# A change to a kernel

A Trainium2 kernel in raw Bass. Each change is traced through the code before it is run; then its result is given, and at the end why.

## The inputs

From the reference program:

~~~python
kernel_name = 'mk_seq_postln_d1_jaxref_r4_906d6c'
~~~

The reference program's inputs, by name, type and shape:

~~~text
L0_attn_x: float32 [8, 512, 256]
L0_attn_W_in: float32 [256, 768]
L0_attn_b_in: float32 [768]
L0_attn_short_w: float32 [768, 3]
L0_attn_short_b: float32 [768]
L0_attn_W1: float32 [3, 64]
L0_attn_b1: float32 [64]
L0_attn_f1: float32 [64]
L0_attn_W2: float32 [64, 64]
L0_attn_b2: float32 [64]
L0_attn_f2: float32 [64]
L0_attn_W3: float32 [64, 256]
L0_attn_b3: float32 [256]
L0_attn_filter_bias: float32 [256]
L0_attn_W_out: float32 [256, 256]
L0_attn_b_out: float32 [256]
L0_ffn_gate_w: float32 [16, 256]
L0_ffn_w1: float32 [16, 128, 256]
L0_ffn_w3: float32 [16, 128, 256]
L0_ffn_w2: float32 [16, 256, 128]
L0_ffn_sw1: float32 [128, 256]
L0_ffn_sw3: float32 [128, 256]
L0_ffn_sw2: float32 [256, 128]
~~~

## The kernel

This version passes the check below. Parts that the changes do not touch are left out, as marked.

~~~python
from contextlib import ExitStack
import numpy as np
import concourse.bass as bass
from concourse import mybir
F32 = mybir.dt.float32
F32R = mybir.dt.float32r
I32 = mybir.dt.int32
U32 = mybir.dt.uint32
ALU = mybir.AluOpType
ACT = mybir.ActivationFunctionType
AXX = mybir.AxisListType.X
P = 128
B, L, D = 8, 512, 256
TT = L // P
DC = D // P
UC = 3 * DC
NF = L // 2 // P
HF = 64
E, TOPK, HID = 16, 4, 128
PARTS = TOPK + 1
NTOK = B * L
ROW = D + 2
UNROLL = 8
# ... lines 24 to 30 stand in the diff
NTILE = most_tiles(B)
# ... lines 32 to 40 stand in the diff
NROWS = E * REGION + SPARE * P
SEG = NCLASS * E
W13, W2 = E * DC * 2 * HID, E * D
NPART = 4
PART = W13 // NPART
LOW = 1024
GROUPS = (range(7), range(7, 13), range(13, TT * TOPK))
END_GROUPS = ((range(5), range(5, 10), range(10, TT * TOPK)), (range(7), range(7, 12), range(12, TT * TOPK)))
NPAD = (E + SPARE) * P
EPS = 1e-5
ROUND = 1.5 * 2.0 ** 23
PI2_HI, PI2_MID, PI2_LO = 6.28125, 0.0019350051879882812, 3.019916050561733e-07
PI_MAX = 3.1415925
def shape_constants():
    n = np.concatenate([np.arange(0, L, 2), np.arange(1, L, 2)])
    ang = np.pi * np.outer(n, 2 * np.arange(L // 2) + 1) / (2 * L)
    fwd = np.concatenate([np.cos(ang), -np.sin(ang)], 1)
    inv = np.concatenate([np.cos(ang.T), -np.sin(ang.T)], 0) / L
    t = np.arange(L, dtype=np.float32) / np.float32(L - 1)
    a = np.float32(2.0 * np.pi) * np.arange(L, dtype=np.float32) / np.float32(L)
    ph = np.float32(0.0001) * a
    pe = np.stack([t, np.cos(ph), -np.sin(ph)], 0).astype(np.float32)
    dmax, dmin = np.log(0.01) / 0.3, np.log(0.01) / 1.5
    deltas = np.abs(np.linspace(dmax, dmin, D).astype(np.float32))
    decay = np.exp(-t[:, None] * deltas[None, :]).astype(np.float32)
    p = np.arange(P)
    tri = (p[:, None] < p[None, :]).astype(np.float32)
    dest = (P * np.arange(TT)[None, :, None] + p[:, None, None]) * PARTS + np.arange(TOPK)[None, None, :]
    pad = np.zeros((NPAD, ROW), np.int32)
    pad[:, ROW - 1] = NTOK * PARTS + np.arange(NPAD)
    pos = np.stack([p, GTILE[0] + p], 1)
    step = np.where(np.arange(SEG) % E == E - 1, 1 - E, 1)
    step[-1] = 0
    tile_at = np.concatenate([pos, P * pos, np.tile(step, (P, 1))], 1)
    return {
        "c_fwd": fwd.astype(np.float32),
        "c_inv": inv.astype(np.float32),
        "c_pe": np.ascontiguousarray(pe[:, ::-1]),
        "c_decay": np.ascontiguousarray(decay[::-1][n]),
        "c_ident": np.eye(P, dtype=np.float32),
        "c_tri": tri,
        "c_eidx": np.tile(np.arange(E, dtype=np.float32), (P, 1)),
        "c_base": np.tile(REGION * np.arange(E, dtype=np.float32), (P, 1)),
        "c_dest": dest.reshape(P, TT * TOPK).astype(np.int32),
# ... lines 85 to 87 left out
def after(eng, sem, value):
    if not isinstance(value, int) or value > 0:
# ... lines 90 to 94 left out
def build(nc, io, out):
    ctx = ExitStack()
    with ctx:
# ... lines 98 to 117 left out
        dest = sb("dest", [P, TT * TOPK], I32)
# ... lines 119 to 135 left out
        row = sb("row", [P, TT, TOPK, ROW])
# ... lines 137 to 144 left out
        onehot = sb("onehot", [P, TT, TOPK, E])
        maskp = sb("maskp", [P, 2 * TT + 1, E])
        base = sb("base", [P, E])
        slot_e = sb("slot_e", [P, TT, E])
        slot_f = sb("slot_f", [P, TT * TOPK])
        slot = [sb(f"slot{q}", [P, TT * TOPK], U32) for q in range(2)]
# ... lines 151 to 162 left out
        cuts = sb("cuts", [P, NCLASS, E])
        edge = sb("edge", [P, NCLASS + 1, E])
# ... lines 165 to 173 left out
        tab_e = sb("tab_e", [1, 2 * AT_Y + NTILE + 2 * UNROLL], I32)
# ... lines 175 to 205 left out
        ty = sb("ty", [P, UNROLL, D])
# ... lines 207 to 212 left out
        row_last = sb("row_last", [P, TT, TOPK, ROW])
# ... lines 214 to 218 left out
        yb_end = [w13_hi[:, t * TOPK * D:(t + 1) * TOPK * D].bitcast(F32) for t in range(TT)]
# ... lines 220 to 240 left out
        scattered = sem("scattered")
        stored = [sem(f"stored{q}") for q in range(2)]
        cut_made, tabled, pad_made, padded, tab_made, tab_ready = (
            sem(n) for n in ("cut_made", "tabled", "pad_made", "padded", "tab_made", "tab_ready"))
# ... lines 245 to 250 left out
        res_out = [sem(f"res_out{u}") for u in range(UNROLL)]
# ... lines 252 to 258 left out
        TAB_AT = ((0, 3, 7, 11), (17, 21, 25, 29))
        ZEROED = 8 + UC
        BATCH_ROWS = 16 * TT * TOPK
# ... lines 262 to 264 left out
        SPREAD = E // UNROLL
        LAST_B = TURN_B + 1
        END_B = B - 1
        ACC_STORED = (B // 2, B // 2 - 1)
        END_HALF = TT // 2
        block = ctx.enter_context(nc.Block())
        def batches(eng, body, first=3, end=B - 1):
            for i in range(first):
                body(i, i % 2, i // 2)
            with eng.Fori((first + 1) // 2, (end + 1) // 2) as h:
                body(2 * h - 1, 1, h - 1)
                body(2 * h, 0, h)
            for i in range(end, B + 1):
                body(i, i % 2, i // 2)
        def in_tail(b):
            return isinstance(b, int) and b >= LAST_B
        def is_last(b):
            return isinstance(b, int) and b == END_B
        def on_pe(b, t):
            return in_tail(b) and t % 2 == 1
        def pe_sums(b, t):
            return 2 * (b - LAST_B) + (t + 1) // 2
        def dve_adds(b, t):
            if in_tail(b):
                return 12 * LAST_B + 6 * (b - LAST_B) + 3 * (t // 2)
            return 12 * b + 3 * t
        def is0(i):
            return isinstance(i, int) and i == 0
        def is1(i):
            return isinstance(i, int) and i == 1
        def has_next(i):
            return not (isinstance(i, int) and i >= B - 1)
        def two_next(i):
            return not (isinstance(i, int) and i >= B - 2)
        def is_end(i):
            return isinstance(i, int) and i == B - 1
        def has_this(i):
            return not (isinstance(i, int) and i == B)
        def x1_bank(i, c):
            return c if is_end(i) else 6 + c
        def zT_bank(i):
            return 4 if is0(i) else 6
# ... lines 307 to 317 stand in the diff
                    between(g)
            with eng.Fori(first // 2, (NSUM if last else NTURN) // 2) as h:
# ... lines 320 to 326 stand in the diff
                for u in range(2 * j, min(2 * j + 2, UNROLL)):
                    last(TURN_B, TURN_B % 2, TURN_B // 2, u)
            for u in range(UNROLL):
                last(LAST_B, LAST_B % 2, LAST_B // 2, u)
            end()
        def back(g, j, q, h, d):
            n = (d - j + PAIRS - 1) // PAIRS
            if n > 0:
                g, j, q, h = g - n, j - d + n * PAIRS, (q - n) % 2, h + (q - n) // 2 if (q - n) // 2 else h
            else:
                j = j - d
            if isinstance(g, int) and not 0 <= g < NTURN:
                return None
            return g, j, q, h, g * PAIRS + j
        @block.sync
        def _(sp):
            for dst, name in ((pe, "c_pe"), (fw1, "W1"), (fpar[:, :], "fpar")):
                sp.dma_start(dst, io[name]).then_inc(ld_net, 16)
            sp.dma_start(xT[:, :, :], io["xT"][0].rearrange("(c p) t -> p c t", p=P)).then_inc(ld_xT, 16)
            sp.dma_start(fw2, io["W2"]).then_inc(ld_net2, 16)
            sp.dma_start(fw3, io["W3b"]).then_inc(ld_decay, 16)
            sp.dma_start(ident[:, :], io["c_ident"]).then_inc(ld_ident, 16)
            sp.wait_ge(ld_xT, 16)
            sp.wait_ge(ld_win, 16)
            sp.dma_start(decay[:, :, :], io["c_decay"].rearrange("(t p) d -> p t d", p=P)).then_inc(ld_decay, 16)
            sp.dma_start(fwd[:, :, :], io["c_fwd"].rearrange("(t p) f -> p t f", p=P)).then_inc(ld_fwd, 16)
            sp.dma_start(inv[:, :, :], io["c_inv"].rearrange("(f p) t -> p f t", p=P)).then_inc(ld_inv, 16)
            sp.dma_start(xtok[:, :, :], io["x"][0].rearrange("(t p) d -> p t d", p=P)).then_inc(ld_xtok, 16)
            sp.dma_start(w_out[:, :, :], io["W_out"].rearrange("(c p) n -> p c n", p=P)).then_inc(ld_out, 16)
            sp.dma_start(bout[:, :], io["b_out"].partition_broadcast(P)).then_inc(ld_out, 16)
            sp.dma_start(gate[:, :, :], io["gate"].rearrange("(c p) n -> p c n", p=P)).then_inc(ld_ffn, 16)
            sp.dma_start(sw13[:, :, :], io["sw13"].rearrange("(c p) n -> p c n", p=P)).then_inc(ld_ffn, 16)
            sp.dma_start(sw2[:, :], io["sw2"]).then_inc(ld_ffn, 16)
            sp.dma_start(base[:, :], io["c_base"]).then_inc(ld_route, 16)
            for dst, name in ((tri, "c_tri"), (eidx, "c_eidx"), (base0, "c_base"), (dest, "c_dest"), (tile_at, "c_tile")):
                sp.dma_start(dst[:, :], io[name]).then_inc(ld_route, 16)
            def load_xT(i):
                sp.wait_ge(pe_u, UC * i)
                sp.dma_start(xT[:, :, :], io["xT"][i].rearrange("(c p) t -> p c t", p=P)).then_inc(ld_xT, 16)
            def table_row(g):
                sp.wait_ge(tab_made, g + 1)
                for n, (tab, at) in enumerate(((tab_row, 0), (tab_e, 2 * AT_Y))):
                    at += g * GTILE[0]
                    sp.dma_start(tab[0:1, at:at + GTILE[g]], tab_col[g][0:GTILE[g], n:n + 1]).then_inc(tab_ready, 16)
            def pad(e, at):
                sp.dma_start(rows_d[bass.ds(at, P), :].bitcast(I32), io["c_pad"][e * P:(e + 1) * P, :]).then_inc(padded, 16)
            def body(i, q, h):
                if two_next(i):
                    load_xT(i + 2)
                if isinstance(i, int) and i == 2:
                    sp.dma_start(rows_d[E * REGION:, :].bitcast(I32), io["c_pad"][E * P:, :]).then_inc(ld_dump, 16)
                if isinstance(i, int) and i == LAST_B + 1:
                    sp.wait_ge(dve_conv, 2 * VC * B)
                    sp.wait_ge(pool_conv, 2 * DC * B)
                    sp.wait_ge(pe_u, UC * B)
                    k = E // NPART
                    for n in range(NPART):
                        sp.dma_start(w13_lo[:, n * PART:(n + 1) * PART].bitcast(F32).rearrange("p (e c n) -> p e c n", e=k, c=DC),
                                     io["w13"][n * k:(n + 1) * k].rearrange("e (c p) n -> p e c n", p=P)).then_inc(ld_w13[n], 16)
                    sp.wait_ge(pe_fwd, 2 * NF * B)
                    sp.wait_ge(dve_Y, 2 * NF * B)
                    sp.dma_start(w2_lo[:, :].bitcast(F32).rearrange("p (e d) -> p e d", e=E),
                                 io["w2"].rearrange("e h d -> h e d")).then_inc(ld_w2, 16)
                    table_row(0)
                if has_next(i):
                    sp.wait_ge(dve_r, 2 * (i + 1))
                    sp.dma_start(xtok[:, :, :], io["x"][i + 1].rearrange("(t p) d -> p t d", p=P)
                                 ).then_inc(ld_xtok, 16)
            load_xT(1)
            batches(sp, body, 3, B - 3)
            sp.wait_ge(ld_dump, 16)
            sp.wait_ge(scattered, BATCH_ROWS * CUTS[0])
            sp.wait_ge(tab_ready, 32)
            sp.wait_ge(dve_r, 2 * B)
            first_row, pad_at, calls = [], [], []
            def turn(g, j, q, h):
# ... lines 403 to 411 stand in the diff
                after(sp, t_yc, 2 * (g * PAIRS + j + 1) - RING)
                for u in (2 * j, 2 * j + 1):
                    sp.dma_start(xt[:, q * UNROLL + u, :], rows_d[bass.ds(first_row[u], P), :]).then_inc(ld_xt[q * UNROLL + u], 16)
            def pads():
                sp.wait_ge(pad_made, 1)
                for half in range(SPREAD):
                    at = load_several(sp, pad_row[0:1, half * UNROLL:(half + 1) * UNROLL], UNROLL, f"pad{half}", NROWS - P)
# ... lines 419 to 438 stand in the diff
                if b:
                    sp.wait_ge(ln_bn, TT * (B + b - 1) + t + 1)
                at = (b * L + t * P) * PARTS
                sp.dma_start(yb[t], parts_d[at:at + P * PARTS, :].rearrange("(p k) d -> p (k d)", k=PARTS)).then_inc(ld_last[t], 16)
            def end():
                for n in range(UNROLL):
                    sp.wait_ge(res_out[n], 16 * NTURN)
                for t in range(TT):
                    at = (END_B * L + t * P) * PARTS
                    sp.dma_start(yb_end[t].rearrange("p (k d) -> p k d", k=TOPK),
                                 parts_d[at:at + P * PARTS, :].rearrange("(p k) d -> p k d", k=PARTS)[:, 0:TOPK, :]
                                 ).then_inc(end_ld[t], 16)
                sp.wait_ge(f_ob, 1)
# ... lines 452 to 458 stand in the diff
        @block.gpsimd
        def _(pool):
            def round_x(i):
                after(pool, pe_u, UC * i)
                pool.dma_start(xT_hi[:, :, :], io["xT"][i].rearrange("(c p) t -> p c t", p=P)).then_inc(ld_xhi, 16)
            def rest_x(i):
                pool.wait_ge(ld_xT, 16 * (i + 1))
                pool.wait_ge(ld_xhi, 16 * i)
                nc.gpsimd.tensor_tensor(out=xT_lo[:, :, :], in0=xT[:, :, :], in1=xT_hi[:, :, :].bitcast(F32),
                                        op=ALU.subtract).then_inc(pool_xlo, 1)
            def add_bias(i):
                pool.wait_ge(ld_xtok, 16 * (i + 1))
                nc.gpsimd.tensor_tensor(out=xtok[:, :, :], in0=xtok[:, :, :],
                                        in1=bout[:, :].unsqueeze(1).broadcast_to([P, TT, D]),
                                        op=ALU.add).then_inc(pool_xb, 1)
            def add_tap(i, q, c):
                pool.wait_ge(act_tap, 2 * DC * i + DC + c + 1)
                nc.gpsimd.tensor_tensor(out=x0[q][:, c, :], in0=x0[q][:, c, :], in1=prodA[:, c, :], op=ALU.add).then_inc(pool_conv, 1)
            def add_newest(i, q, c):
                pool.wait_ge(pool_conv, 2 * (DC * i + c) + 1)
                nc.gpsimd.tensor_tensor(out=x0[q][:, c, :], in0=x0[q][:, c, :], in1=up[VC + c][:, 2:], op=ALU.add).then_inc(pool_conv, 1)
            round_x(1)
            pool.wait_ge(dve_z, DC)
            for c in range(DC):
                add_tap(0, 0, c)
                add_newest(0, 0, c)
            rest_x(1)
            pool.wait_ge(ld_out, 32)
            add_bias(0)
            def body(i, q, h):
                if is0(i):
                    pool.dma_start(w13_hi[:, :].rearrange("p (e c n) -> p e c n", e=E, c=DC),
                                   io["w13"].rearrange("e (c p) n -> p e c n", p=P)).then_inc(ld_moe, 16)
                    pool.dma_start(w2_hi[:, :].rearrange("p (e d) -> p e d", e=E),
                                   io["w2"].rearrange("e h d -> h e d")).then_inc(ld_moe, 16)
                third = not (is0(i) or is1(i))
                if third:
                    pool.wait_ge(pe_x1T, DC * i)
                    scatters(i - 2, q, groups_of(i - 2)[1])
                if not has_this(i):
# ... lines 499 to 504 left out
                if not is0(i) and has_this(i):
# ... lines 506 to 508 left out
                if third and has_this(i):
# ... lines 510 to 518 left out
                if not is0(i):
                    pool.wait_ge(dve_slot, SLOT_N * i)
                    pool.wait_ge(dve_row, 3 * i)
                    if not (isinstance(i, int) and i >= B - 1):
# ... lines 523 to 525 left out
            def groups_of(b):
                return END_GROUPS[b - B + 2] if isinstance(b, int) and b >= B - 2 else GROUPS
            def scatters(b, q, group):
                for n in group:
                    if isinstance(b, int) and b >= B - 2 and n % TOPK == 0:
                        pool.wait_ge(act_row, TT * b + n // TOPK + 1)
                    scatter(n, q, row_of(b))
            def scatter(n, q, src):
                pool.indirect_dma_start(
                    out=rows_d, out_offset=bass.IndirectOffsetOnAxis(ap=slot[q][:, n:n + 1], axis=0),
                    in_=src[:, n // TOPK, n % TOPK, :], in_offset=None).then_inc(scattered, 16)
            batches(pool, body, 3, B - 3)
# ... lines 538 to 540 left out
            def behind(k, pairs):
                return min(k + pairs + 1, NTURN * PAIRS) if isinstance(k, int) else k + pairs + 1
            def turn(g, j, q, h):
                pair = back(g, j, q, h, AT_Y)
                if pair:
# ... lines 546 to 550 left out
                    for u in (2 * v, 2 * v + 1):
# ... lines 552 to 554 left out
                        pool.indirect_dma_start(
                            out=parts_d,
                            out_offset=bass.IndirectOffsetOnAxis(ap=goes[:, q_ * UNROLL + u:q_ * UNROLL + u + 1].bitcast(U32), axis=0),
                            in_=ty[:, u, :], in_offset=None
                        ).then_inc(res_out[u], 16)
            def last(b, q, h, u):
                if 0 < b <= TURN_B and u == 0:
                    pool.wait_ge(ln_var, B + b)
                    pool.wait_ge(act_x1, TT * (B + b - 1))
                    nc.gpsimd.tensor_tensor(out=rstd[:, :], in0=var[:, :], in1=mhalf[:, :], op=ALU.pow).then_inc(f_root, 1)
            def end():
                pass
            tiles(pool, turn, 2, None, last, end)
        @block.tensor
        def _(pe_e):
# ... lines 570 to 654 left out
            def body(i, q, h):
                if has_this(i):
# ... lines 657 to 664 left out
                if not is0(i):
                    transpose_x1(i, q)
                    if is_end(i):
                        gates(i)
                if has_this(i):
# ... lines 670 to 681 left out
                if is_end(i):
# ... lines 683 to 685 left out
                elif not has_this(i):
# ... lines 687 to 695 left out
                if has_this(i) and not is_end(i):
# ... lines 697 to 700 left out
            def transpose_x1(i, q):
                pe_e.wait_ge(act_x1, TT * i)
                if is_end(i):
                    pe_e.wait_ge(dve_acc, 2 * (i - 1))
                elif has_this(i):
# ... lines 706 to 747 left out
            batches(pe_e, body)
# ... lines 749 to 751 left out
            def products(parts, x, ps, first, last):
# ... lines 753 to 755 left out
                return te_.matmul(ps, x_lo, w_hi, start=False, stop=last)
            expert, calls = [], []
            def load_experts(g):
                calls.append(g)
                n = 2 * (PAIRS - AT_H + AT_Y)
                expert[:] = load_several(pe_e, tab_e[0:1, bass.ds(g * UNROLL, n)], n, f"expert{len(calls)}", E - 1)
            def turn(g, j, q, h):
# ... lines 763 to 765 left out
                if pair:
                    _, v, _, _, k = pair
                    if isinstance(k, int) and k == 0:
# ... lines 769 to 774 left out
                if pair:
                    _, v, _, _, k = pair
                    if isinstance(k, int) and k == 0:
# ... lines 778 to 788 left out
                    if isinstance(k, int) and k == 0:
                        shared_out(B, 6)
                pair = back(g, j, q, h, 0)
                if pair:
                    for a in range(2):
                        at = q * UNROLL + 2 * j + a
# ... lines 795 to 800 left out
                if pair:
                    _, v, _, _, k = pair
                    if isinstance(k, int) and k == 0:
# ... lines 804 to 813 left out
            def sum_one(b, t):
# ... lines 815 to 821 left out
                if is_last(b):
                    part = [yb_end[t][:, k * D:(k + 1) * D] for k in range(TOPK)] + [acc[:, t, :]]
# ... lines 824 to 826 left out
            def last(b, q, h, u):
                if in_tail(b) and u % 2 == 0 and on_pe(b, u // 2):
                    sum_one(b, u // 2)
            def end():
                sum_one(END_B, 1)
                sum_one(END_B, 3)
            tiles(pe_e, turn, 4, second_table, last, end)
        @block.scalar
        def _(act):
# ... lines 836 to 883 left out
            def store_acc(i, q):
                act.wait_ge(dve_acc, 2 * (i + 1))
                sc.dma_start(parts_d[bass.ds(i * L * PARTS, L * PARTS), :].rearrange("(t p k) d -> p t k d", p=P, k=PARTS)[:, :, TOPK, :],
# ... lines 887 to 901 left out
            def body(i, q, h):
                if has_this(i):
# ... lines 904 to 910 left out
                if not has_this(i):
                    fill_rows(i - 2, q, range(2))
                if has_this(i):
                    copy_even(i, 1, pe_fwd, act_even)
                if has_this(i) and not (is0(i) or is1(i)):
# ... lines 916 to 922 left out
                if not has_this(i):
# ... lines 924 to 930 left out
                if not has_this(i):
                    fill_rows(i - 2, q, range(3, TT))
                    fill_rows(i - 1, 1 - q)
                if not is0(i) and not is_end(i):
                    silu(i - 1)
                if not has_this(i):
# ... lines 937 to 939 left out
                if has_this(i):
# ... lines 941 to 948 left out
            def fill_rows(i, q, ts=range(TT)):
                if row_of(i) is row:
                    after(act, scattered, BATCH_ROWS * i)
                for t in ts:
                    sc.copy(row_of(i)[:, t, :, 0:D], x1[q][:, t:t + 1, :].broadcast_to([P, TOPK, D])).then_inc(act_row, 1)
            batches(act, body)
            def turn(g, j, q, h):
# ... lines 956 to 972 left out
                if pair:
                    g_, v, q_, _, k = pair
                    act.wait_ge(t_y, k + 1)
                    for u in (2 * v, 2 * v + 1):
                        after(act, res_out[u], 16 * g_)
                    at = q_ * UNROLL + 2 * v
                    sc.copy(goes[:, at:at + 2], xt[:, at:at + 2, D + 1].bitcast(I32)).then_inc(t_goes, 1)
                    for n, u in enumerate((2 * v, 2 * v + 1)):
                        sc.activation(ty[:, u, :], bank[6 + v % 2][:, n * D:(n + 1) * D], ACT.Identity,
                                      scale=xt[:, q_ * UNROLL + u, D:D + 1]).then_inc(t_yc, 1)
# ... lines 983 to 995 left out
            def last(b, q, h, u):
                t = u // 2
                if b > TURN_B and u == 0:
                    drain_root(b - 1)
                if in_tail(b) and u % 2 and on_pe(b, t):
                    copy_sum(b, q, t)
                if b:
                    if u in (5, 6):
                        finish(b - 1, 1 - q, h if q else h - 1, u - 5)
                    if u == 7:
                        store(b - 1, 1 - q)
# ... lines 1007 to 1013 left out
            def end():
# ... lines 1015 to 1034 left out
            tiles(act, turn, 2, None, last, end)
        @block.vector
        def _(dve):
# ... lines 1038 to 1042 left out
            ve.memset(cuts[:, :, :], 0.0).then_inc(zeroed, 1)
# ... lines 1044 to 1132 left out
                    dve.wait_ge(pool_conv, 2 * DC * (i + 1))
                def split(ap):
                    return ap.rearrange("p s (h d) -> p s h d", d=D)
                ve.tensor_tensor(prodA[:, :, :], V[:, :, :], spec[:, f, :, :], ALU.mult).then_inc(dve_mul, 1)
                ve.tensor_tensor(split(prodB[:, :, :]), split(V[:, :, :]), split(spec[:, f, :, :])[:, :, ::-1, :],
                                 ALU.mult).then_inc(dve_mul, 1)
                dve.wait_ge(dve_mul, n + 2)
                ve.tensor_tensor(V[:, :, 0:D], prodA[:, :, 0:D], prodA[:, :, D:], ALU.subtract).then_inc(dve_prod, 1)
                ve.tensor_tensor(V[:, :, D:], prodB[:, :, 0:D], prodB[:, :, D:], ALU.add).then_inc(dve_prod, 1)
                dve.wait_ge(dve_prod, n + 2)
                if f == 0:
                    after(dve, pe_y, DC * i)
                ve.tensor_tensor(Y[:, f, 0, :], V[:, 0, :], V[:, 1, :], ALU.add).then_inc(dve_Y, 1)
                ve.tensor_tensor(Y[:, f, 1, :], V[:, 0, :], V[:, 1, :], ALU.subtract).then_inc(dve_Y, 1)
            def body(i, q, h):
                if has_this(i):
                    for f in range(NF):
                        product(i, f)
                        if is_end(i) and f == 0:
                            logits(i)
                if has_next(i):
                    for n in range(VC):
                        conv(i + 1, n)
                    make_z(i + 1)
                if is_end(i):
                    top(i)
                if has_this(i):
                    after(dve, pe_o, 2 * i)
                    for c in range(DC):
                        dve.wait_ge(pe_y, DC * i + c + 1)
                        dve.wait_ge(pool_conv, 2 * DC * (i + 1))
                        ve.scalar_tensor_tensor(yx[:, c, :].rearrange("p (m s) -> p m s", s=2),
                                                bank[4 + c][:, :].rearrange("p (s m) -> p m s", s=2), f_bias[:, c:c + 1],
                                                x0[q][:, c, :].rearrange("p (m s) -> p m s", s=2),
                                                ALU.add, ALU.mult).then_inc(dve_y, 1)
                if is_end(i):
                    slots(i, q, h, 6)
                    residual(i)
                    norm_scales(i)
                    dve.wait_ge(ld_moe, 32)
# ... lines 1173 to 1179 stand in the diff
                    low13(2)
                    gated(i - 1)
                    logits(i, 4)
                    low13(3)
                    top(i)
                    add_shared(i - 1, 1 - q, h - 1 if q == 0 else h)
                    for n in range(4, 6):
                        low13(n)
                    slots(i, q, h, 5)
                    dve.wait_ge(dve_slot, SLOT_N * (i - 1) + 2)
                    ve.tensor_copy(pad_row[:, :], base[0:1, :]).then_inc(pad_made, 1)
                    end_rows(i - 1)
                    for n in range(6, W13 // LOW):
                        low13(n)
                    for n in range(W2 // LOW):
                        low2(n)
                    return
                if not is0(i):
                    logits(i)
                    top(i)
                    gated(i)
                residual(i)
                if not is0(i):
                    add_shared(i, q, h)
                norm_scales(i)
                if not is0(i):
                    slots(i, q, h, 6)
                    end_rows(i - 1)
            def low13(n):
                if n % (PART // LOW) == 0:
                    dve.wait_ge(ld_w13[n // (PART // LOW)], 16)
                at = slice(n * LOW, (n + 1) * LOW)
                ve.tensor_tensor(w13_lo[:, at], w13_lo[:, at].bitcast(F32), w13_hi[:, at].bitcast(F32),
                                 ALU.subtract).then_inc(lo_made, 1)
            def low2(n):
                if n == 0:
                    dve.wait_ge(ld_w2, 16)
                at = slice(n * LOW, (n + 1) * LOW)
                ve.tensor_tensor(w2_lo[:, at], w2_lo[:, at].bitcast(F32), w2_hi[:, at].bitcast(F32),
                                 ALU.subtract).then_inc(lo_made, 1)
            def logits(i, at=0):
# ... lines 1221 to 1224 left out
                ve.tensor_tensor(lg[:, :, :], lgt, lmax[:, :].unsqueeze(2).broadcast_to([P, TT, E]),
                                 ALU.subtract).then_inc(dve_lg, 1)
            def top(i):
                n0 = TOP_N * (i - 1)
                dve.wait_ge(act_exp, i)
                dve.sem_inc(dve_seen, 1)
                for t in range(TT):
                    ve.max(m8[:, t, :], ex[:, t, :]).then_inc(dve_top, 1)
                dve.wait_ge(dve_top, n0 + TT)
                ve.tensor_reduce(out=den[:, :], in_=m8[:, :, 0:TOPK], axis=AXX, op=ALU.add).then_inc(dve_top, 1)
                for t in range(TT):
                    ve.max_index(i8[:, t, :], m8[:, t, :], ex[:, t, :]).then_inc(dve_top, 1)
                dve.wait_ge(dve_top, n0 + 2 * TT + 1)
                ve.reciprocal(rden[:, :], den[:, :]).then_inc(dve_top, 1)
                ve.tensor_tensor(onehot[:, :, :, :],
                                 eidx[:, :].unsqueeze(1).unsqueeze(1).broadcast_to([P, TT, TOPK, E]),
                                 i8[:, :, 0:TOPK].unsqueeze(3).broadcast_to([P, TT, TOPK, E]),
                                 ALU.is_equal).then_inc(dve_top, 1)
                dve.wait_ge(dve_top, n0 + 2 * TT + 3)
                after(dve, pe_rank, i - 1)
                ve.tensor_reduce(out=maskp[:, TT:2 * TT, :], in_=onehot[:, :, :, :].rearrange("p t k e -> p t e k"),
                                 axis=AXX, op=ALU.add).then_inc(dve_top, 1)
            def gated(i):
                dve.wait_ge(act_silu, i)
                ve.tensor_tensor(aT[:, :], bank[3][:, :], aT[:, :], ALU.mult).then_inc(dve_aT, 1)
            def add_shared(i, q, h, at=0):
                after(dve, stored[q], 16 * h)
                for a in range(2):
                    dve.wait_ge(pe_sh, 2 * (i - 1) + a + 1)
                    ve.tensor_tensor(acc[:, 2 * a:2 * a + 2, :], bank[at + a][:, :].rearrange("p (t d) -> p t d", d=D),
                                     x1[1 - q][:, 2 * a:2 * a + 2, :], ALU.add).then_inc(dve_acc, 1)
            def slots(i, q, h, at):
                n0 = SLOT_N * (i - 1)
                rank = bank[at][:, 0:(TT + 1) * E].rearrange("p (t e) -> p t e", e=E)
                dve.wait_ge(pe_rank, i)
                ve.tensor_tensor(slot_e[:, :, :], rank[:, 0:TT, :], base[:, :].unsqueeze(1).broadcast_to([P, TT, E]),
                                 ALU.add).then_inc(dve_slot, 1)
                dve.wait_ge(dve_slot, n0 + 1)
                ve.tensor_tensor(base[:, :], base[:, :], rank[:, TT, :], ALU.add).then_inc(dve_slot, 1)
                ve.tensor_tensor(onehot[:, :, :, :], onehot[:, :, :, :],
                                 slot_e[:, :, :].unsqueeze(2).broadcast_to([P, TT, TOPK, E]), ALU.mult).then_inc(dve_slot, 1)
                dve.wait_ge(dve_slot, n0 + 3)
                ve.tensor_reduce(out=slot_f[:, :], in_=onehot[:, :, :, :].rearrange("p t k e -> p (t k) e"),
# ... lines 1268 to 1282 stand in the diff
                for a in range(2):
                    dve.wait_ge(pe_o, 2 * i + a + 1)
                    ve.tensor_tensor(r[:, 2 * a:2 * a + 2, :].rearrange("p t d -> p (t d)"), bank[4 + a][:, :],
                                     xtok[:, 2 * a:2 * a + 2, :].rearrange("p t d -> p (t d)"), ALU.add).then_inc(dve_r, 1)
                dve.wait_ge(dve_r, 2 * (i + 1))
                for t in range(TT):
                    norm_stats(r, t)
                norm_var(i)
            def end_rows(i):
                if row_of(i) is row:
                    after(dve, scattered, BATCH_ROWS * i)
                ve.tensor_tensor(row_of(i)[:, :, :, D], m8[:, :, 0:TOPK], rden[:, :].unsqueeze(2).broadcast_to([P, TT, TOPK]),
                                 ALU.mult).then_inc(dve_row, 1)
                ve.tensor_copy(row_of(i)[:, :, :, D + 1].bitcast(I32), dest[:, :].rearrange("p (t k) -> p t k", k=TOPK)
                               ).then_inc(dve_row, 1)
                dve.wait_ge(dve_row, 3 * i + 2)
                ve.tensor_scalar(dest[:, :], dest[:, :], L * PARTS, None, ALU.add).then_inc(dve_row, 1)
            def table(g, parts=range(4)):
                for part in parts:
                    steps = [TAB_AT[g][part]]
                    def step(ins):
                        steps[0] += 1
                        ins.then_inc(tabled, 1)
                        dve.wait_ge(tabled, steps[0])
                    if part == 0:
                        if g:
                            step(ve.tensor_copy(cuts[:, NCLASS - 1, :], base[:, :]))
                        step(ve.tensor_tensor(cnt[:, 0, :], cuts[:, 0, :], base0[:, :], ALU.subtract))
                        step(ve.scalar_tensor_tensor(cnt[:, 1:, :], cuts[:, 1:, :], float(P - 1),
                                                     base0[:, :].unsqueeze(1).broadcast_to([P, NCLASS - 1, E]),
                                                     ALU.add, ALU.subtract))
                        step(ve.tensor_copy(cnt_i, cnt))
                    if part == 1:
                        step(ve.tensor_scalar(cnt_i, cnt_i, P.bit_length() - 1, None, ALU.arith_shift_right))
                        step(ve.tensor_copy(edge[:, 1:, :], cnt_i))
                        step(ve.tensor_tensor(cnt, edge[:, 1:, :], edge[:, 0:NCLASS, :], ALU.subtract))
                        step(ve.tensor_tensor_scan(cend, ones[:, 0:SEG], cnt.rearrange("p k e -> p (k e)"), 0.0, ALU.mult, ALU.add))
                    if part == 2:
                        step(ve.tensor_tensor(cnt, edge[:, 1:, :], cend.rearrange("p (k e) -> p k e", e=E), ALU.subtract))
                        step(ve.scalar_tensor_tensor(cnt, cnt, float(P), base0[:, :].unsqueeze(1).broadcast_to([P, NCLASS, E]),
                                                     ALU.mult, ALU.add))
                        val, mv = cnt.rearrange("p k e -> p (k e)"), move
                        step(ve.tensor_tensor(mv[:, 0:SEG - 1], val[:, 1:SEG], val[:, 0:SEG - 1], ALU.subtract))
                        step(ve.tensor_scalar(mv[:, SEG - 1:SEG], edge[:, NCLASS, E - 1:E], float(-P), float(REGION), ALU.mult, ALU.add))
                    if part == 3:
                        step(ve.tensor_scalar(past[:, 0, :], cend, tile_at[:, g:g + 1], None, ALU.is_le))
                        step(ve.tensor_tensor(past[:, 1, :], past[:, 0, :], tile_at[:, 4:4 + SEG], ALU.mult))
                        step(ve.tensor_tensor(past[:, 0, :], past[:, 0, :], move, ALU.mult))
                        step(ve.tensor_reduce(out=tab_f, in_=past, axis=AXX, op=ALU.add))
                        step(ve.tensor_scalar(tab_col[g][:, 0:1], tab_f[:, 0:1], tile_at[:, 2 + g:3 + g], None, ALU.add))
                        step(ve.tensor_copy(tab_col[g][:, 1:2], tab_f[:, 1:2]))
                        ve.sem_inc(tab_made, 1)
            batches(dve, body)
            def turn(g, j, q, h):
                if isinstance(g, int) and g == 1:
                    table(1, (j,))
                pair = back(g, j, q, h, AT_A)
                if pair:
                    _, v, _, _, k = pair
                    dve.wait_ge(t_ahi, k + 1)
                    ve.tensor_tensor(taT_lo[:, v % 2, :, :].rearrange("p a t -> p (a t)"), bank[4 + v % 2][:, 0:2 * P],
                                     taT_hi[:, v % 2, :, :].rearrange("p a t -> p (a t)").bitcast(F32), ALU.subtract
                                     ).then_inc(t_alo, 1)
                pair = back(g, j, q, h, AT_H)
                if pair:
                    _, v, _, _, k = pair
                    dve.wait_ge(t_sl, k + 1)
                    ve.tensor_tensor(ta[:, v % 2, :, :], bank[2 + v % 2][:, :].rearrange("p (a n) -> p a n", a=2)[:, :, HID:],
                                     tsl[:, v % 2, :, :], ALU.mult).then_inc(t_a, 1)
                pair = back(g, j, q, h, 0)
                if pair:
                    _, v, _, _, k = pair
                    dve.wait_ge(t_xhi, k + 1)
                    ve.tensor_tensor(xtT_lo[:, v % 2, :, :, :].rearrange("p a c t -> p (a c t)"), bank[v % 2][:, :],
                                     xtT_hi[:, v % 2, :, :, :].rearrange("p a c t -> p (a c t)").bitcast(F32), ALU.subtract
                                     ).then_inc(t_xlo, 1)
                    if isinstance(k, int) and k == 1:
                        gated(B)
                    if isinstance(k, int) and k == 2:
                        add_shared(B, B % 2, B // 2, 6)
            def sum_parts(b, q, t, part):
                n = dve_adds(b, t)
                dst, src = s1[q][:, t, :], yb_end[t] if is_last(b) else yb[t]
                fifth = acc[:, t, :] if is_last(b) else src[:, TOPK * D:PARTS * D]
                if part == 0:
                    if is_last(b):
                        dve.wait_ge(end_ld[t], 16)
                    else:
                        dve.wait_ge(ld_last[t], 16 * (b + 1))
                    dve.wait_ge(act_x1, TT * (B + b - 1))
                    ve.tensor_tensor(src[:, 0:2 * D], src[:, 0:2 * D], src[:, 2 * D:4 * D], ALU.add).then_inc(f_add, 1)
                    dve.wait_ge(f_add, n + 1)
                    ve.tensor_tensor(dst, src[:, 0:D], src[:, D:2 * D], ALU.add).then_inc(f_add, 1)
                if part == 1:
                    dve.wait_ge(f_add, n + 2)
                    ve.tensor_tensor(dst, dst, fifth, ALU.add).then_inc(f_add, 1)
                    dve.wait_ge(f_add, n + 3)
# ... lines 1380 to 1383 left out
            def norm_end(b):
                if b < TURN_B:
                    dve.wait_ge(f_root, b + 1)
                else:
                    dve.wait_ge(drain_sd, b - TURN_B + 1)
                    ve.reciprocal(rstd[:, :], sd[:, :]).then_inc(drain_rstd, 1)
                    dve.wait_ge(drain_rstd, b - TURN_B + 1)
# ... lines 1391 to 1410 left out
            def last(b, q, h, u):
                if b and u == 0:
                    norm_var(B + b - 1)
                if b and u == 4:
                    norm_end(b - 1)
                if not on_pe(b, u // 2):
                    sum_parts(b, q, u // 2, u % 2)
                elif u % 2:
                    pe_stats(b, q, u // 2)
            def end():
# ... lines 1421 to 1436 left out
            tiles(dve, turn, 2, None, last, end)
# ... lines 1438 to 1471 left out
~~~

## The check

Each version is built for the chip and then run in the instruction-level simulator with its race detector on. The run must end, and the outputs must be finite and agree with the reference within bounds. A version can fail by a data race, a semaphore race, a deadlock, NaN or inf, wrong values, a read of memory that it has not written, or a refusal by the build. The simulator fills memory that was never written with NaN and refuses most reads of bytes that still belong to an earlier tile.

## Change 1, to the kernel above

~~~diff
--- before.py
+++ after.py
@@ -24,7 +24,7 @@
 AT_H, AT_A, AT_Y = 2, 4, 5
 PAIRS = UNROLL // 2
 RING = 2 * UNROLL
-CUTS = (2, 4, 6, 7)
+CUTS = (3, 5, 6, 7)
 NCLASS = len(CUTS) + 2
 def most_tiles(batches):
     return -(-((batches * L * TOPK + E * (P - 1)) // P) // UNROLL) * UNROLL
@@ -32,9 +32,10 @@
 NTURN, NTURN2 = NTILE // UNROLL, most_tiles(CUTS[-1]) // UNROLL
 SPLIT = 2
 TURN_B = B - 3
-NSUM = NTURN - SPLIT * TURN_B
+NSUM = NTURN - SPLIT * (TURN_B - 1)
+UNITS = UNROLL * TURN_B
 TFULL = (CUTS[0] * L * TOPK - E * (P - 1)) // P // UNROLL
-GTILE = [CUTS[-2] * L * TOPK // P // UNROLL * UNROLL]
+GTILE = [(B - 2) * L * TOPK // P // UNROLL * UNROLL]
 GTILE.append(NTILE - GTILE[0])
 SPARE = NTILE - B * L * TOPK // P
 REGION = B * L + P
@@ -307,11 +308,14 @@
         def row_of(i):
             return row_last if isinstance(i, int) and i == B - 1 else row
         def tiles(eng, turn, first, between=None, last=None, end=None):
-            def group(g, q, h, b=None):
+            def group(g, q, h, sums=False):
                 for j in range(PAIRS):
                     turn(g, j, q, h)
-                    if b is not None:
-                        last(b, b % 2, b // 2, (g - NSUM) % SPLIT * PAIRS + j)
+                    if sums:
+                        step, steps = (g - NSUM) * PAIRS + j, (NTURN - NSUM) * PAIRS
+                        for n in range(UNITS * step // steps, UNITS * (step + 1) // steps):
+                            b = n // UNROLL
+                            last(b, b % 2, b // 2, n % UNROLL)
             for g in range(first):
                 group(g, g % 2, g // 2)
                 if between:
@@ -320,7 +324,7 @@
                 group(2 * h, 0, h)
                 group(2 * h + 1, 1, h)
             for g in range(NSUM, NTURN):
-                group(g, g % 2, g // 2, (g - NSUM) // SPLIT)
+                group(g, g % 2, g // 2, True)
             for j in range(AT_Y):
                 g = NTURN + j // PAIRS
                 turn(g, j % PAIRS, g % 2, g // 2)
@@ -403,9 +407,6 @@
                 if not back(g, j, q, h, 0):
                     return
                 if j == 0:
-                    if isinstance(g, int) and g == TFULL:
-                        sp.wait_ge(scattered, BATCH_ROWS * B)
-                        sp.wait_ge(padded, 16 * E)
                     calls.append(g)
                     first_row[:] = load_several(sp, tab_row[0:1, bass.ds(g * UNROLL, UNROLL)], UNROLL,
                                                 f"row{len(calls)}", NROWS - P)
@@ -419,20 +420,22 @@
                     for u in range(UNROLL):
                         pad(half * UNROLL + u, at[u])
             def between(g):
+                if g == 1:
+                    pads()
+                if g == 2:
+                    table_row(1)
                 if g == TFULL - 1:
-                    pads()
-                if g == TFULL:
-                    table_row(1)
-                if g == TFULL + 1:
                     sp.wait_ge(tab_ready, 64)
+                    sp.wait_ge(scattered, BATCH_ROWS * B)
+                    sp.wait_ge(padded, 16 * E)
             def last(b, q, h, u):
                 if u == 1:
                     if b == 0:
                         for n in range(2):
                             sp.wait_ge(stored[n], 16 * ACC_STORED[n])
-                    if in_tail(b) or q == 0:
+                    if b in (0,) + CUTS:
                         for n in range(UNROLL):
-                            sp.wait_ge(res_out[n], 16 * (most_tiles(b + 1 if in_tail(b) else b + 2) // UNROLL))
+                            sp.wait_ge(res_out[n], 16 * (most_tiles(min(c for c in CUTS if c > b)) // UNROLL))
                 if u % 2:
                     load_part(b, u // 2)
             def load_part(b, t):
@@ -452,7 +455,7 @@
                 sp.wait_ge(act_x1, TT * 2 * B - 1)
                 sp.dma_start(out[END_B, L // 2:, :].rearrange("(t p) d -> p t d", p=P), ob[END_B % 2][:, END_HALF:, :]
                              ).then_inc(end_stored, 16)
-            tiles(sp, turn, 4, between, last, end)
+            tiles(sp, turn, TFULL, between, last, end)
             sp.wait_ge(stored[0], 16 * (ACC_STORED[0] + B // 2))
             sp.wait_ge(stored[1], 16 * (ACC_STORED[1] + B // 2))
             sp.wait_ge(end_stored, 16)
@@ -1173,7 +1176,7 @@
                     for n in range(2):
                         low13(n)
                     end_rows(i - 1)
-                    dve.wait_ge(cut_made, 3 * (B // 2 - 1) + 1)
+                    dve.wait_ge(cut_made, CUTS[-3] + 3)
                     table(0)
                     return
                 if not has_this(i):
@@ -1268,15 +1271,16 @@
                                  axis=AXX, op=ALU.add).then_inc(dve_slot, 1)
                 dve.wait_ge(dve_slot, n0 + 4)
                 ve.tensor_copy(slot[1 - q][:, :], slot_f[:, :]).then_inc(dve_slot, 1)
-                if q == 0 and has_this(i):
+                late = i - CUTS[-2] if isinstance(i, int) else -1
+                if q == 1 and late < 0:
                     ve.tensor_copy(cuts[:, 0:2, :], cuts[:, 2:3, :].broadcast_to([P, 2, E])).then_inc(cut_made, 1)
-                    dve.wait_ge(cut_made, 3 * h - 2)
-                    ve.tensor_copy(cuts[:, 2, :], cuts[:, 3, :]).then_inc(cut_made, 1)
-                    dve.wait_ge(cut_made, 3 * h - 1)
+                    dve.wait_ge(cut_made, 2 * h + 1)
                     dve.wait_ge(dve_slot, n0 + 2)
-                    ve.tensor_copy(cuts[:, 3:, :], base[:, :].unsqueeze(1).broadcast_to([P, NCLASS - 3, E])).then_inc(cut_made, 1)
-                if is_end(i):
-                    ve.tensor_copy(cuts[:, NCLASS - 2:, :], base[:, :].unsqueeze(1).broadcast_to([P, 2, E])).then_inc(cut_made, 1)
+                    ve.tensor_copy(cuts[:, 2:, :], base[:, :].unsqueeze(1).broadcast_to([P, NCLASS - 2, E])).then_inc(cut_made, 1)
+                if 0 <= late < 2:
+                    dve.wait_ge(cut_made, CUTS[-3] + 1 + late)
+                    ve.tensor_copy(cuts[:, 3 + late:, :], base[:, :].unsqueeze(1).broadcast_to([P, NCLASS - 3 - late, E])
+                                   ).then_inc(cut_made, 1)
             def residual(i):
                 after(dve, act_x1, TT * i)
                 dve.wait_ge(pool_xb, i + 1)
~~~

### Trace

1. Hunks in order.
 - `CUTS` goes from (2,4,6,7) to (3,5,6,7). It feeds `NCLASS`, `NTURN2`, `TFULL` and the `scattered` wait.
 - `NSUM` uses `TURN_B - 1`, `UNITS` is new, and `GTILE[0]` is written with `B - 2`.
 - `tiles`/`group` spread the `last` units over the closing turns by a fraction instead of one per step.
 - The call over `range(NSUM, NTURN)` passes `True`.
 - The sync `turn` loses its `scattered` and `padded` waits at `g == TFULL`.
 - The sync `between` takes constants 1 and 2 and receives those waits. The `res_out` wait in `last` is keyed on `CUTS`.
 - Sync `tiles` starts with `first = TFULL`.
 - The vector wait before `table(0)` becomes `CUTS[-3] + 3` on `cut_made`.
 - The vector `slots` code that writes `cuts` and increments `cut_made` is rewritten around `late`.

2. Constants. `most_tiles(b)` is (16b + 15) rounded up to a multiple of 8, so b = 8 gives 144 and `NTILE` = 144, `NTURN` = 18. `most_tiles(7)` = 128, so `NTURN2` stays 16. `TURN_B` = 5, `LAST_B` = 6. `NSUM` goes from 18 - 10 = 8 to 18 - 8 = 10. `UNITS` = 40. `TFULL` = (6144 - 2032) // 128 // 8 = 32 // 8 = 4, formerly 2. `GTILE[0]` = 6*2048/128 = 96 on both sides. `NCLASS` remains 6, so no buffer changes size.

3. Does the new `group` still issue every unit once? There are `steps` = 8*4 = 32 steps for 40 units. Step 0 issues n from 0 to 1, so unit 0. Step 3 issues range(3, 5), two units. Step 31 issues range(38, 40), two units. The ranges tile 0 to 39, so b runs 0 to 4 with u from 0 to 7 in order. This runs identically on every engine, and the tail from `TURN_B` follows as before. The coverage is complete.

4. Does the loop over `h` still meet its ends? `Fori(first // 2, NSUM // 2)` for the sync engine is Fori(2, 5), turns 4 to 9, and for the engines with `first` = 2 it is Fori(1, 5), turns 2 to 9. `NSUM` is even, so the static turns start at 10. No turn is skipped.

5. Does sync read rows too early? Turns 0 to 3 cover tiles 0 to 31. Class 0 holds at least (6144 - 16*127)/128 = 32.1, so 32 full tiles from three batches, and sync waits `scattered >= BATCH_ROWS * CUTS[0]` before the first. `between(3)` then waits for `tab_ready` 64, all of `scattered` and `16 * E` of `padded`, before turn 4. `pads()` runs at `between(1)` and `table_row(1)` at `between(2)`, as they did with `TFULL` = 2. The moved waits sit ahead of the first tile that needs them.

6. Does `res_out` wait enough? At b = 0 the minimum of `CUTS` above 0 is 3, and `most_tiles(3)` is 64, or 8 turns. This covers batches 0 to 2, and the next wait is at b = 3: `most_tiles(5)` = 96, 12 turns. Then b = 5 waits 14 and b = 6 waits 16. For b = 7, `b in (0,) + CUTS` holds, and `min(c for c in CUTS if c > b)` would be a `min` of an empty sequence. Does `last` ever receive b = 7? `tiles` calls it with b up to `LAST_B` = 6, so no; batch 7 is handled by `end()`. At b = 3, unit 25 is met at step 20, in turn 15, while 12 turns are required: those scatters trail their loads by `AT_Y` = 5 pairs, and turns up to 13 are already past that lag. This is satisfiable.

7. Now the vector `cuts` code. Which i values are Python integers on this engine? The call is `batches(dve, body)`, with defaults `first=3, end=B - 1`. So 0, 1, 2 are integers; `eng.Fori((3 + 1) // 2, (7 + 1) // 2)` runs h = 2, 3 and covers i = 3, 4, 5, 6 as `2 * h - 1` and `2 * h`, with h the loop variable; then `range(7, 9)` gives integers 7 and 8. Hence i = 6 is a runtime expression, not an `int`. The sync and Pool engines do use `batches(..., 3, B - 3)`, where 5 and 6 are integers, but the vector call is printed without those arguments.

8. Run `slots` with that. `late = i - CUTS[-2] if isinstance(i, int) else -1`, where `CUTS[-2]` = 6.
 - i = 1: q = 1, late = -5. The first copy makes `cut_made` 1, the wait is `2 * h + 1` = 1, and the second copy makes 2.
 - i = 2: q = 0, late = -4, nothing.
 - i = 3 (h - 1 = 1 is passed as h): late = -1, wait 3, count ends at 4.
 - i = 4: q = 0, nothing.
 - i = 5 (h = 2): wait 5, count ends at 6. `cuts[:, 0:2]` now holds the cut after 3 batches and `cuts[:, 2:]` the cut after 5.
 - i = 6: q = 0 and late = -1. The first branch needs q == 1, and `0 <= late < 2` is false at trace time. No instruction is emitted.

9. i = 7: it is an integer, late = 1. The emitted line is `dve.wait_ge(cut_made, CUTS[-3] + 1 + late)`, with `CUTS[-3]` = 5, so the value is 7. The count stands at 6. Does anything else raise `cut_made`? The passing version gave 3 increments at each of i = 2, 4, 6 and 1 at the end, 10 in all, and its wait was `3 * (B // 2 - 1) + 1` = 10, so these copies were the only source it counted. The zeroing `memset` increments `zeroed`, not `cut_made`. The increment from 6 to 7 was meant to come from late = 0, which is i = 6, never emitted.

10. Consequences. The only later increment of `cut_made` is the copy behind that very wait on the vector queue, so the engine cannot pass. `table(0)` also wants `CUTS[-3] + 3` = 8, and only 7 could ever be reached. With `tab_made` never raised, sync stops in `table_row(0)` and the remaining engines starve behind it.

11. Does something fail before this? The earlier batches use the unchanged code, and the copies at i = 1, 3, 5 are ordered by the waits at `2 * h + 1` and, for `base`, `n0 + 2`. Their operands are SBUF fp32 copies with a broadcast source, legal on the vector engine. On the next odd trip the first copy reads `cuts[:, 2:3, :]`, written two bodies earlier on the same queue, with no `cut_made` wait directly ahead; the intervening `dve_slot` waits and many instructions lie between. The skill's Vector page says program order alone does not make a same-engine read-after-write safe, but the measured hazard is for consecutive instructions, and the second copy's completion is not waited on by name. A race report there is possible but lesser: the old code also left its last `cuts[:, 3:]` write unwaited before the next round's `cuts[:, 3, :]` read, apart from the same kind of later waits.

12. Weighing. The row ordering, the unit spread and the `res_out` counts hold up. The unemitted i = 6 branch leaves `cut_made` at 6 against a wait for 7 on every schedule, so the forecast is a hang on the vector engine in the body for i = 7. A race on `cuts` is a distant second.

Verdict before the run: it deadlocks (chance of passing: 3 in 100).

### Result

The version deadlocked.

~~~text
DeadlockException: Deadlock detected!
simulate(): machine quiescent with 7 timeline(s) still parked — deadlock:
  Core 0: DVE waits for an instruction of its own.
  The program has branches, so an instruction said to be still to come may never run.
  Core 0: DVE is stuck at I-9930 (TensorCopy, kernel.py:1282): cut_made (Sem174) is 6 and must be >= 7. DVE I-9930 (TensorCopy, kernel.py:1282) would add 1, but DVE is stuck at it.
  Core 0: SP is stuck at I-123 (DMACopy, kernel.py:374): tab_made (Sem178) is 0 and must be >= 1. DVE I-10000 (EventSemaphore, just before kernel.py:1215) would add 1, but comes 39 instructions after I-9930, where DVE is stuck; 1 more instruction would add to it.
  Core 0: ACT is stuck at I-8240 (Activation, kernel.py:945): ln_var (Sem121) is 7 and must be >= 8. DVE I-9951 (TensorScalarPtr, kernel.py:1096) would add 1, but comes 13 instructions after I-9930, where DVE is stuck; 7 more instructions would add to it.
  Core 0: PE is stuck at I-3173 (EventSemaphore, just before kernel.py:714): act_x1 (Sem150) is 28 and must be >= 32. ACT I-8243 (Activation, kernel.py:912) would add 1, but comes 2 instructions after I-8240, where ACT is stuck; 34 more instructions would add to it.
  Core 0: PL is stuck at I-1487 (EventSemaphore, just before kernel.py:537): dve_row (Sem165) is 18 and must be >= 21. DVE I-9961 (TensorTensor, kernel.py:1298) would add 1, but comes 19 instructions after I-9930, where DVE is stuck; 5 more instructions would add to it.
~~~

## Trying a fix

Steps 7 to 10 found this fault: `batches(dve, body)` leaves i = 6 a runtime value, so the `late == 0` copy is never emitted. DVE is therefore stuck at I-9930 with `cut_made` 6 against 7. The repair unrolls bodies 5 and 6 on DVE.

~~~diff
--- before.py
+++ after.py
@@ -1337,5 +1337,5 @@
                         step(ve.tensor_copy(tab_col[g][:, 1:2], tab_f[:, 1:2]))
                         ve.sem_inc(tab_made, 1)
-            batches(dve, body)
+            batches(dve, body, 3, B - 3)
             def turn(g, j, q, h):
                 if isinstance(g, int) and g == 1:
~~~

With end = 5 the loop covers i = 3 and 4, and 5 to 8 are integers. `cut_made` then reads 2, 4, 6 after the odd bodies, 7 after i = 6 and 8 after i = 7, which meets every wait. The cuts stand after 3, 5, 6 and 7 batches. The risks are a left-out DVE line that treats an integer 5 or 6 differently, and a race in the later tile turns that the hang hid. Chance of passing: 85 in 100.

The patched version passed the check.

The pass confirms the missing copy as the fault, with the rest of change 1 kept; the patched version was not run on a chip. The patch cures: the copy is now issued, with the cut after six batches, and no wait is lowered. It gives up two looped vector bodies, i = 5 and 6, which are written out instead. The odd bodies of the forecast's 2, 4, 6 are i = 1, 3 and 5.

## Why change 1 failed

A Python test on a loop variable is decided once, when the program is built, so a copy that needs i as an integer is not issued for trips in which i is a runtime expression of that engine's `Fori`. The old branch tested `q == 0 and has_this(i)`, and both hold in the body for `2 * h` with i still an expression. A chip would hang as well: the wait is in the program, and the Trainium skill's page on debugging hangs lists unsatisfiable semaphore waits as a cause.

The trace in hindsight. The forecast was right, by the true cause. Step 7 decided it, by asking which i are integers on the vector engine; steps 8 and 9 carried the count from there.

Step 11 is false where it says "the old code also left its last `cuts[:, 3:]` write unwaited". The old `dve.wait_ge(cut_made, 3 * h - 2)` asks for 4 at h = 2: the three earlier increments and the first copy, so that write was waited on. Step 10's "the remaining engines starve behind it", said of sync, is false too: in the message ACT and Pool wait on vector instructions and PE waits on ACT, none of them on SP.

Step 11 is also false in "The earlier batches use the unchanged code": the copies at i = 1, 3 and 5 are the rewritten ones.

The lesser risk that step 11 named, the first copy reading `cuts[:, 2:3, :]` without a `cut_made` wait directly ahead, is in the patched version too, and the race detector did not report it. By the Vector page of the Trainium skill, the stale reads were measured between two consecutive instructions, and one intervening vector instruction removed them. Here many vector instructions and waits on their completion lie between the write and the read, so this is no fault shown by the run or by that measurement.

To carry over. When emitted instructions come to depend on `isinstance(i, int)`, list for that engine which trips its own loop call unrolls, then count the semaphore trip by trip against each wait.
